# A change to a kernel

A Trainium2 kernel in Tile for eight cores. Each change is traced through the code before it is run; then its result is given, and at the end why.

## The inputs

From the reference program:

~~~python
kernel_name = 'mk_seq_postln_d1_jaxref_r4_e78b05'
~~~

The reference program's inputs, by name, type and shape, before any split over the cores:

~~~text
L0_attn_x: bfloat16 [2, 4096, 256]
L0_attn_w_q: bfloat16 [256, 256]
L0_attn_w_k: bfloat16 [256, 256]
L0_attn_w_v: bfloat16 [256, 256]
L0_attn_g_q: bfloat16 [16]
L0_attn_g_k: bfloat16 [16]
L0_attn_w_o: bfloat16 [256, 256]
L0_attn_b_o: bfloat16 [256]
L0_attn_gamma: bfloat16 [256]
L0_attn_beta: bfloat16 [256]
L0_ffn_w_gate: bfloat16 [704, 256]
L0_ffn_w_up: bfloat16 [704, 256]
L0_ffn_w_down: bfloat16 [256, 704]
~~~

## The kernel

This version passes the check below. Lines that stand in the diff are not repeated here, as marked.

~~~python
# ... lines 1 to 5 stand in the diff
I32 = mybir.dt.int32
# ... lines 7 to 24 stand in the diff
        mp = es.enter_context(tc.sbuf_pool(name="mod", bufs=6))
# ... lines 26 to 114 stand in the diff
        wdT = cp.tile([128, 6, 256], B, name="wdT")
        late = {}
        def rsqrt(dst, src, n, tag):
            t1 = wk.tile([128, n], F, name="rs1", tag="rs1" + tag)
            t2 = wk.tile([128, n], F, name="rs2", tag="rs2" + tag)
            V.tensor_scalar(t1[:].bitcast(I32), src.bitcast(I32), 1, None, ALU.logical_shift_right)
            V.tensor_scalar(t1[:].bitcast(I32), t1[:].bitcast(I32), -1.0, float(0x5F3759DF), ALU.mult, ALU.add)
            for it in range(3):
                V.tensor_tensor(t2[:], t1[:], t1[:], ALU.mult)
                V.scalar_tensor_tensor(t2[:], t2[:], -0.5, src, ALU.mult, ALU.mult)
                V.scalar_tensor_tensor(dst if it == 2 else t1[:], t2[:], 1.5, t1[:], ALU.add, ALU.mult)
        def ln_stats(src, n, tag):
            st = wk.tile([128, n, 6], F, name="st", tag="st" + tag)
            mv = wk.tile([128, n, 2], F, name="mv", tag="mv" + tag)
            for i in range(n):
# ... lines 130 to 146 stand in the diff
            V.tensor_reduce(am[:], g3(src), axis=AX.X, op=ALU.max, apply_absolute_value=True)
# ... lines 148 to 262 stand in the diff
                    r = 128 if i < 5 else 64
# ... lines 264 to 312 stand in the diff
                T.transpose(ph[0:r, i, :], hq[:, 128 * i : 128 * i + r], idb[:])
# ... lines 314 to 404 stand in the diff
~~~

## The check

Each version is built for the chip and then run in the instruction-level simulator with its race detector on. The run must end, and the outputs must be finite and agree with the reference within bounds. A version can fail by a data race, a semaphore race, a deadlock, NaN or inf, wrong values, a read of memory that it has not written, or a refusal by the build. The simulator fills memory that was never written with NaN and refuses most reads of bytes that still belong to an earlier tile. Tile gives a tile its slot at its first write; tiles of one tag take their slots in the order in which the code first writes them, while other ready work may be reordered; a deadlock over slots is found when the kernel is built.

## Change 1, to the kernel above

~~~diff
--- before.py
+++ after.py
@@ -1,5 +1,6 @@
 import concourse.bass as bass
 from concourse import mybir
+from contextlib import ExitStack
 F = mybir.dt.float32
 B = mybir.dt.bfloat16
 H = mybir.dt.float16
@@ -7,18 +8,76 @@
 ACTF = mybir.ActivationFunctionType
 ALU = mybir.AluOpType
 AX = mybir.AxisListType
+ET = mybir.EngineType
 SHARP = 15.0
 THR = 0.27
 NT = 32
-NG = 44
+MAGIC = 1.5 * 2.0**22
+CHUNKS = ((0, 512), (512, 384), (896, 128))
+SEGS = 4
+class Sched:
+    def __init__(self):
+        self.now = 0.0
+        self.free = dict(dve=0.0, pool=0.0, pe=0.0, act=0.0)
+        self.pm = [0.0, 0.0]
+        self.tasks = []
+    def add(self, gen, name=None):
+        self.tasks.append([gen, 0.0, 0, name])
+        return self.tasks[-1]
+    def _issue(self, t):
+        need = t[2]
+        start = max(self.now, t[1])
+        try:
+            chain, nxt = next(t[0])
+        except StopIteration:
+            self.tasks.remove(t)
+            return
+        if need:
+            start = max(start, self.pm[0])
+        for e, c in chain:
+            start = max(start, self.free[e]) + c
+            self.free[e] = start
+            start += 0.15
+        if need:
+            self.pm.pop(0)
+            self.pm.append(start)
+        t[1] = start
+        t[2] = nxt
+    def step(self, dt, act=True):
+        lim = 1.0
+        n = 0
+        progress = True
+        while progress and n < 4:
+            progress = False
+            for t in list(self.tasks):
+                if t[1] > self.now + 0.1:
+                    continue
+                if t[2] and self.pm[0] > self.now + 0.1:
+                    continue
+                if self.free["dve"] > self.now + lim or self.free["pe"] > self.now + 0.5:
+                    break
+                self._issue(t)
+                n += 1
+                progress = True
+                break
+        self.now += dt
+        self.free["pe"] = max(self.free["pe"], self.now)
+    def drain(self, until=None):
+        while self.tasks and (until is None or until in self.tasks):
+            best = None
+            for k, t in enumerate(self.tasks):
+                r = max(t[1], self.pm[0] if t[2] else 0.0)
+                r = max(r, self.now)
+                if best is None or r < best[0] - 1e-9:
+                    best = (r, t)
+            self.now = max(self.now, best[0])
+            self._issue(best[1])
 def input_shard_spec():
     return {"L0_attn_x": ("core_a", None, None)}
 def kernel(tc, ins, outs):
     nc = tc.nc
-    x = ins["L0_attn_x"]
     out = outs[0]
     V, S, G, T = nc.vector, nc.scalar, nc.gpsimd, nc.tensor
-    from contextlib import ExitStack
     with ExitStack() as es:
         cp = es.enter_context(tc.sbuf_pool(name="const", bufs=1))
         wk = es.enter_context(tc.sbuf_pool(name="work", bufs=2))
@@ -26,89 +85,103 @@
         psS = es.enter_context(tc.psum_pool(name="psS", bufs=2))
         psA = es.enter_context(tc.psum_pool(name="psA", bufs=2))
         psM = es.enter_context(tc.psum_pool(name="psM", bufs=2))
-        pid = nc.sync.partition_id()
-        xo = cp.tile([128, 8, 256], B, name="xo")
-        xs = x[0, :, :]
-        for c in range(2):
-            nc.sync.dma_start(
-                out=xo[:, 4 * c : 4 * c + 4, :],
-                in_=xs[bass.ds((pid % 4) * 1024 + 512 * c, 512), :].rearrange("(t p) d -> p t d", p=128),
-            )
+        es.enter_context(tc.manual_schedule(engines={ET.PE, ET.Activation, ET.DVE, ET.Pool, ET.SP}))
+        xs = ins["L0_attn_x"][0, :, :]
         xb = cp.tile([128, NT, 256], B, name="xb", tag="big")
-        xsv = xs.rearrange("(t p) d -> p t d", p=128)
         wraw = cp.tile([128, 3, 2, 256], B, name="wraw")
-        for i, n in enumerate(("q", "k", "v")):
-            nc.scalar.dma_start(out=wraw[:, i], in_=ins["L0_attn_w_" + n][:, :].rearrange("(k p) n -> p k n", p=128))
-        for b in range(8):
-            nc.sync.dma_start(out=xb[:, 4 * b : 4 * b + 4, :], in_=xsv[:, 4 * b : 4 * b + 4, :])
         gam = cp.tile([128, 2], B, name="gam")
         bet = cp.tile([128, 2], B, name="bet")
-        nc.scalar.dma_start(out=gam[:], in_=ins["L0_attn_gamma"][:].rearrange("(k p) -> p k", p=128))
-        nc.scalar.dma_start(out=bet[:], in_=ins["L0_attn_beta"][:].rearrange("(k p) -> p k", p=128))
-        gqk = cp.tile([128, 2], B, name="gqk")
-        for h in range(8):
-            nc.gpsimd.dma_start(out=gqk[16 * h : 16 * h + 16, 0:1], in_=ins["L0_attn_g_q"][:].unsqueeze(1))
-            nc.gpsimd.dma_start(out=gqk[16 * h : 16 * h + 16, 1:2], in_=ins["L0_attn_g_k"][:].unsqueeze(1))
+        grow = cp.tile([128, 2, 16], B, name="grow")
+        bo = cp.tile([128, 256], B, name="bo")
         wo = cp.tile([128, 4, 256], B, name="wo")
-        V.memset(wo[:], 0.0)
-        wov = ins["L0_attn_w_o"][:, :].rearrange("(b j e d) n -> j d b e n", b=2, j=4, e=2, d=16)
-        for j in range(4):
-            for b in range(2):
-                nc.scalar.dma_start(out=wo[32 * j : 32 * j + 16, 2 * b : 2 * b + 2, :], in_=wov[j, :, b])
-        bo = cp.tile([128, 256], B, name="bo")
-        nc.scalar.dma_start(out=bo[:], in_=ins["L0_attn_b_o"][:].unsqueeze(0).to_broadcast((128, 256)))
         wgr = cp.tile([128, 2, 6, 256], B, name="wgr", tag="s8")
         wdr = cp.tile([128, 2, 704], B, name="wdr")
-        G.memset(wgr[64:128, :, 5, :], 0.0)
-        for i, n in enumerate(("gate", "up")):
-            w = ins["L0_ffn_w_" + n]
-            nc.gpsimd.dma_start(out=wgr[:, i, 0:5, :], in_=w[0:640, :].rearrange("(t p) d -> p t d", p=128))
-            nc.gpsimd.dma_start(out=wgr[0:64, i, 5, :], in_=w[640:704, :])
-        nc.gpsimd.dma_start(out=wdr[:], in_=ins["L0_ffn_w_down"][:, :].rearrange("(t p) d -> p t d", p=128))
+        xo = cp.tile([128, 8, 256], B, name="xo")
+        def load_xb(b, eng):
+            eng.dma_start(out=xb[:, 4 * b : 4 * b + 4, :], in_=xs[512 * b : 512 * b + 512, :].rearrange("(p t) d -> p t d", t=4))
+        def load_w(i, n, eng):
+            eng.dma_start(out=wraw[:, i], in_=ins["L0_attn_w_" + n][:, :].rearrange("(k p) n -> p k n", p=128))
+        load_xb(0, S)
+        load_w(1, "k", S)
+        S.dma_start(out=gam[:], in_=ins["L0_attn_gamma"][:].rearrange("(k p) -> p k", p=128))
+        S.dma_start(out=bet[:], in_=ins["L0_attn_beta"][:].rearrange("(k p) -> p k", p=128))
+        load_w(0, "q", S)
+        load_w(2, "v", S)
+        for i, n in enumerate(("q", "k")):
+            S.dma_start(out=grow[:, i, :], in_=ins["L0_attn_g_" + n][:].unsqueeze(0).to_broadcast((128, 16)))
+        pid = nc.sync.partition_id()
+        def load_xo(q0, nq, eng):
+            nt = nq // 128
+            eng.dma_start(
+                out=xo[:, q0 // 128 : q0 // 128 + nt, :],
+                in_=xs[bass.ds((pid % 4) * 1024 + q0, nq), :].rearrange("(p t) d -> p t d", t=nt),
+            )
+        load_xo(*CHUNKS[0], nc.sync)
+        for b in range(1, 8):
+            load_xb(b, nc.sync)
+        wov = ins["L0_attn_w_o"][:, :].rearrange("(b j e d) n -> j d b e n", b=2, j=4, e=2, d=16)
+        for c in CHUNKS[1:]:
+            load_xo(*c, nc.sync)
+        nc.sync.dma_start(out=bo[:], in_=ins["L0_attn_b_o"][:].unsqueeze(0).to_broadcast((128, 256)))
         idf = cp.tile([128, 128], F, name="idf")
         G.memset(idf[:], 0.0)
         G.affine_select(out=idf[:], in_=idf[:], compare_op=ALU.not_equal, fill=1.0, base=0, pattern=[[-1, 128]], channel_multiplier=1)
+        bm = cp.tile([128, 8], F, name="bm")
+        G.memset(bm[:], 1.0)
+        G.affine_select(out=bm[:], in_=bm[:], compare_op=ALU.is_ge, fill=0.0, base=0, pattern=[[-16, 8]], channel_multiplier=1)
+        G.affine_select(out=bm[:], in_=bm[:], compare_op=ALU.is_ge, fill=0.0, base=15, pattern=[[16, 8]], channel_multiplier=-1)
         idb = cp.tile([128, 128], B, name="idb")
         idh = cp.tile([128, 128], H, name="idh")
         V.tensor_copy(idb[:], idf[:])
         V.tensor_copy(idh[:], idf[:])
-        bm = cp.tile([128, 8], F, name="bm")
-        G.memset(bm[:], 1.0)
-        G.affine_select(out=bm[:], in_=bm[:], compare_op=ALU.is_ge, fill=0.0, base=0, pattern=[[-16, 8]], channel_multiplier=1)
-        G.affine_select(out=bm[:], in_=bm[:], compare_op=ALU.is_ge, fill=0.0, base=15, pattern=[[16, 8]], channel_multiplier=-1)
-        gqf = cp.tile([128, 2], F, name="gqf")
-        V.tensor_copy(gqf[:], gqk[:])
+        Vp = cp.tile([128, NT, 16, 32], B, name="Vp")
+        for t in range(8):
+            G.memset(Vp[:, 4 * t : 4 * t + 4, :, 16:32].bitcast(F) if False else Vp[:, 4 * t : 4 * t + 4, :, 16:32], 0.0)
+        G.memset(wo[:], 0.0)
+        G.memset(wgr[64:128, :, 5, :], 0.0)
+        for j in range(4):
+            for b in range(2):
+                nc.sync.dma_start(out=wo[32 * j : 32 * j + 16, 2 * b : 2 * b + 2, :], in_=wov[j, :, b])
+        for i, n in enumerate(("gate", "up")):
+            w = ins["L0_ffn_w_" + n]
+            nc.sync.dma_start(out=wgr[:, i, 0:5, :], in_=w[0:640, :].rearrange("(t p) d -> p t d", p=128))
+            nc.sync.dma_start(out=wgr[0:64, i, 5, :], in_=w[640:704, :])
+        nc.sync.dma_start(out=wdr[:], in_=ins["L0_ffn_w_down"][:, :].rearrange("(t p) d -> p t d", p=128))
+        mk = cp.tile([128, 2], F, name="mk")
+        gamf = cp.tile([128, 2], F, name="gamf")
+        wqk = cp.tile([128, 2, 2, 256], B, name="wqk")
+        betb = cp.tile([128, 2, 128], B, name="betb")
+        bias = cp.tile([128, 2, 256], F, name="bias")
         Gk = cp.tile([128, 8], H, name="Gk")
-        V.tensor_scalar(Gk[:], bm[:], gqf[:, 1:2], None, ALU.mult)
-        gqm = cp.tile([128, 8], F, name="gqm")
-        V.tensor_scalar(gqm[:], bm[:], gqf[:, 0:1], None, ALU.mult)
         Gq = cp.tile([128, 2, 4, 32], H, name="Gq")
-        mk = cp.tile([128, 2], F, name="mk")
-        for e in range(2):
-            src = gqm[:].rearrange("p (j e) -> p j e", e=2)[:, :, e : e + 1]
-            V.tensor_copy(Gq[:, e], src.to_broadcast((128, 4, 32)))
-            V.tensor_reduce(mk[:, e : e + 1], bm[:].rearrange("p (j e) -> p j e", e=2)[:, :, e], axis=AX.X, op=ALU.add)
-        ebias = cp.tile([128, 1], F, name="ebias")
-        V.memset(ebias[:], -2.0 * SHARP * THR)
-        gamf = cp.tile([128, 2], F, name="gamf")
-        V.tensor_copy(gamf[:], gam[:])
-        wqk = cp.tile([128, 2, 2, 256], B, name="wqk")
-        for i in range(2):
+        def consts1():
+            V.tensor_copy(gamf[:], gam[:])
+            for i in (1, 0):
+                for k in range(2):
+                    V.tensor_scalar(wqk[:, i, k, :], wraw[:, i, k, :], gamf[:, k : k + 1], None, ALU.mult)
             for k in range(2):
-                V.tensor_scalar(wqk[:, i, k, :], wraw[:, i, k, :], gamf[:, k : k + 1], None, ALU.mult)
-        betb = cp.tile([128, 2, 128], B, name="betb")
-        for k in range(2):
-            V.tensor_copy(betb[:, k, :], bet[:, k : k + 1].to_broadcast((128, 128)))
-        bias = cp.tile([128, 2, 256], F, name="bias")
-        pb = psM.tile([128, 512], F, name="pm", tag="pm")
-        for i in range(2):
-            for k in range(2):
-                T.matmul(pb[:, 256 * i : 256 * i + 256], lhsT=betb[:, k, :], rhs=wraw[:, i, k, :], start=(k == 0), stop=(k == 1))
-        V.tensor_copy(bias[:], pb[:].rearrange("p (i n) -> p i n", i=2))
+                V.tensor_copy(betb[:, k, :], bet[:, k : k + 1].to_broadcast((128, 128)))
+            pb = psM.tile([128, 512], F, name="pm", tag="pm")
+            for i in (1, 0):
+                for k in range(2):
+                    T.matmul(pb[:, 256 * i : 256 * i + 256], lhsT=betb[:, k, :], rhs=wraw[:, i, k, :], start=(k == 0), stop=(k == 1))
+            V.tensor_copy(bias[:], pb[:].rearrange("p (i n) -> p i n", i=2))
+            for e in range(2):
+                V.tensor_reduce(mk[:, e : e + 1], bm[:].rearrange("p (j e) -> p j e", e=2)[:, :, e], axis=AX.X, op=ALU.add)
+            m16 = wk.tile([128, 16], F, name="m16", tag="m16")
+            V.tensor_reduce(m16[:], idf[:].rearrange("p (h d) -> p d h", h=8), axis=AX.X, op=ALU.add)
+            gqf = cp.tile([128, 2], F, name="gqf")
+            for i in range(2):
+                g1 = wk.tile([128, 16], F, name="g1", tag="g1")
+                V.tensor_tensor(g1[:], grow[:, i, :], m16[:], ALU.mult)
+                V.tensor_reduce(gqf[:, i : i + 1], g1[:], axis=AX.X, op=ALU.add)
+            V.tensor_scalar(Gk[:], bm[:], gqf[:, 1:2], None, ALU.mult)
+            gqm = cp.tile([128, 8], F, name="gqm")
+            V.tensor_scalar(gqm[:], bm[:], gqf[:, 0:1], None, ALU.mult)
+            for e in range(2):
+                src = gqm[:].rearrange("p (j e) -> p j e", e=2)[:, :, e : e + 1]
+                V.tensor_copy(Gq[:, e], src.to_broadcast((128, 4, 32)))
         kT = cp.tile([128, 2, 4096], H, name="kT")
-        Vp = cp.tile([128, NT, 16, 32], B, name="Vp")
-        for t in range(4):
-            G.memset(Vp[:, 8 * t : 8 * t + 8, :, 16:32], 0.0)
         qm = cp.tile([128, 2, 2, 1024], H, name="qm")
         gq = cp.tile([128, 4, 1024], B, name="gq")
         wgT = cp.tile([128, 2, 2, 704], B, name="wgT")
@@ -130,17 +203,18 @@
                 V.bn_stats(st[:, i, :], src[i])
             for i in range(n):
                 V.bn_aggr(mv[:, i, :], st[:, i, :])
+            return mv
+        def ln_rstd(mv, n, tag):
             ve = wk.tile([128, n], F, name="ve", tag="ve" + tag)
             V.tensor_scalar(ve[:], mv[:, :, 1], 1e-5, None, ALU.add)
             rs = wk.tile([128, n], F, name="rstd", tag="rstd" + tag)
             rsqrt(rs[:], ve[:], n, "ln" + tag)
-            return mv, rs
-        MAGIC = 1.5 * 2.0**22
-        def quant(dst, src, ng, tag):
+            return rs
+        def quant(dst, src, ng):
             n = ng * 16
-            am = wk.tile([128, ng], F, name="am", tag="am" + tag)
-            sc = wk.tile([128, ng], F, name="scl", tag="scl" + tag)
-            inv = wk.tile([128, ng], F, name="inv", tag="inv" + tag)
+            am = wk.tile([128, ng], F, name="am", tag="am")
+            sc = wk.tile([128, ng], F, name="scl", tag="scl")
+            inv = wk.tile([128, ng], F, name="inv", tag="inv")
             a = wk.tile([128, n], F, name="qa", tag="qa")
             p = wk.tile([128, n], F, name="qp", tag="qp")
             g3 = lambda ap: ap.rearrange("p (g k) -> p g k", k=16)
@@ -148,115 +222,128 @@
             V.tensor_scalar(sc[:], am[:], (1.0 + 2.0**-22) / 6.0, 1e-12, ALU.mult, ALU.max)
             V.reciprocal(inv[:], sc[:])
             V.tensor_tensor(g3(a[:]), g3(src), inv[:].unsqueeze(2).to_broadcast((128, ng, 16)), ALU.mult)
+            u = n / 960.0
+            yield [("dve", 2 * u + 0.3 + ng * 0.0084)], 0
             V.tensor_scalar(p[:].bitcast(I32), a[:].bitcast(I32), 0x7F800000, None, ALU.bitwise_and)
             V.tensor_scalar(p[:], p[:], 1.0, MAGIC, ALU.max, ALU.mult)
             V.tensor_tensor(a[:], a[:], p[:], ALU.add)
+            yield [("dve", 2 * u + 0.3)], 0
             V.tensor_tensor(a[:], a[:], p[:], ALU.subtract)
             V.tensor_tensor(g3(dst), g3(a[:]), sc[:].unsqueeze(2).to_broadcast((128, ng, 16)), ALU.mult)
-        def proj_block(src, is_q, b4):
-            mv, rs = ln_stats([src[:, i, :] for i in range(4)], 4, "p")
+            yield [("dve", 2 * u + 0.2)], 0
+        def transpose_in(src, nt, tagp):
+            pz = psM.tile([128, 2, 512], B, name="pz", tag="pm")
+            for i in range(nt):
+                for k in range(2):
+                    T.transpose(pz[:, k, 128 * i : 128 * i + 128], src[:, i, 128 * k : 128 * k + 128], idb[:])
+            zT = wk.tile([128, 2, 512], B, name="zT", tag=tagp)
+            V.tensor_copy(zT[:, :, : 128 * nt], pz[:, :, : 128 * nt])
+            return zT
+        def proj(src, nt, is_q, tok0, fast=False):
+            n = 128 * nt
+            mv = ln_stats([src[:, i, :] for i in range(nt)], nt, "p")
+            yield [("dve", 0.42 * nt)], 0
+            rs = ln_rstd(mv, nt, "p")
             z = wk.tile([128, 4, 256], B, name="z", tag="z")
-            for i in range(4):
+            for i in range(nt):
                 V.tensor_scalar(z[:, i, :], src[:, i, :], mv[:, i, 0:1], rs[:, i : i + 1], ALU.subtract, ALU.mult)
-            yield
-            pz = psM.tile([128, 2, 512], B, name="pz", tag="pm")
-            for i in range(4):
-                for k in range(2):
-                    T.transpose(pz[:, k, 128 * i : 128 * i + 128], z[:, i, 128 * k : 128 * k + 128], idb[:])
-            zT = wk.tile([128, 2, 512], B, name="zT", tag="zT")
-            V.tensor_copy(zT[:], pz[:])
-            yield
+            yield [("dve", 1.2 + 0.27 * nt)], 1
+            zT = transpose_in(z, nt, "zT")
+            yield [("pe", 0.11 * nt), ("dve", 0.12 + 0.13 * nt)], 0 if is_q else 1
             if not is_q:
-                px = psM.tile([128, 2, 512], B, name="px", tag="pm")
-                for i in range(4):
+                xT = transpose_in(src, nt, "xT")
+                yield [("pe", 0.11 * nt), ("dve", 0.12 + 0.13 * nt)], 1
+            w = 0 if is_q else 1
+            for b in range(2):
+                cs = slice(128 * b, 128 * b + 128)
+                pk = psM.tile([128, 4, 128], F, name="pk", tag="pm")
+                for i in range(nt):
                     for k in range(2):
-                        T.transpose(px[:, k, 128 * i : 128 * i + 128], src[:, i, 128 * k : 128 * k + 128], idb[:])
-                xT = wk.tile([128, 2, 512], B, name="xT", tag="xT")
-                V.tensor_copy(xT[:], px[:])
-                yield
-            w = 0 if is_q else 1
-            kb = wk.tile([128, 4, 256], F, name="kb", tag="kb")
-            for hf in range(2):
-                pk = psM.tile([128, 2, 256], F, name="pk", tag="pm")
-                for i in range(2):
-                    for k in range(2):
-                        T.matmul(pk[:, i, :], lhsT=zT[:, k, 256 * hf + 128 * i : 256 * hf + 128 * i + 128], rhs=wqk[:, w, k, :], start=(k == 0), stop=(k == 1))
-                V.tensor_tensor(kb[:, 2 * hf : 2 * hf + 2, :], pk[:], bias[:, w : w + 1, :].to_broadcast((128, 2, 256)), ALU.add)
-                yield
-            sq = wk.tile([128, 4, 256], F, name="sq", tag="sq", bufs=1)
-            G.tensor_tensor(sq[:], kb[:], kb[:], ALU.mult)
-            yield
-            n2 = wk.tile([128, 64], F, name="n2", tag="n2")
-            V.tensor_reduce(n2[:], sq[:].rearrange("p t (h d) -> p (t h) d", d=16), axis=AX.X, op=ALU.add)
-            V.tensor_scalar(n2[:], n2[:], 1e-24, None, ALU.max)
-            rn = wk.tile([128, 64], F, name="rn", tag="rn")
-            rsqrt(rn[:], n2[:], 64, "n")
-            yield
-            kh = wk.tile([128, 4, 256], H, name="kh", tag="kh")
-            G.tensor_tensor(kh[:].rearrange("p t (h d) -> p (t h) d", d=16), kb[:].rearrange("p t (h d) -> p (t h) d", d=16), rn[:].unsqueeze(2).to_broadcast((128, 64, 16)), ALU.mult)
-            yield
-            pt = psM.tile([128, 2, 512], H, name="pt", tag="pm")
-            for i in range(4):
-                for k in range(2):
-                    T.transpose(pt[:, k, 128 * i : 128 * i + 128], kh[:, i, 128 * k : 128 * k + 128], idh[:])
-            tok = slice(512 * b4, 512 * b4 + 512)
-            if not is_q:
-                V.tensor_copy(kT[:, :, tok], pt[:])
-                yield
-                pg = psM.tile([128, 4, 16], F, name="pg", tag="pm")
-                for i in range(4):
-                    for b in range(2):
-                        T.matmul(pg[:, i, 8 * b : 8 * b + 8], lhsT=kT[:, b, 512 * b4 + 128 * i : 512 * b4 + 128 * i + 128], rhs=Gk[:], start=True, stop=True)
-                gk = wk.tile([128, 4, 16], F, name="gk", tag="gk")
-                S.activation(gk[:], pg[:], ACTF.Sigmoid)
-                V.tensor_scalar(gk[:], gk[:], 0.75, 0.25, ALU.mult, ALU.add)
-                yield
-                for hf in range(2):
-                    pv = psM.tile([128, 2, 256], F, name="pv", tag="pm")
-                    for i in range(2):
+                        T.matmul(pk[:, i, :], lhsT=zT[:, k, 128 * i : 128 * i + 128], rhs=wqk[:, w, k, cs], start=(k == 0), stop=(k == 1))
+                kb = wk.tile([128, 4, 128], F, name="kb", tag="kb")
+                V.tensor_tensor(kb[:, :nt], pk[:, :nt], bias[:, w : w + 1, cs].to_broadcast((128, nt, 128)), ALU.add)
+                yield [("pe", 0.11 * nt), ("dve", 0.12 + 0.14 * nt)], 0
+                sq = wk.tile([128, 4, 128], F, name="sq", tag="sq")
+                if fast:
+                    S.activation(sq[:, :nt], kb[:, :nt], ACTF.Square)
+                    yield [("act", 0.2 + 0.11 * nt)], 0
+                else:
+                    G.tensor_tensor(sq[:, :nt], kb[:, :nt], kb[:, :nt], ALU.mult)
+                    yield [("pool", 0.1 + 0.29 * nt)], 0
+                n2 = wk.tile([128, 32], F, name="n2", tag="n2")
+                rn = wk.tile([128, 32], F, name="rn", tag="rn")
+                nh = 8 * nt
+                hd = lambda ap: ap.rearrange("p t (h d) -> p (t h) d", d=16)
+                V.tensor_reduce(n2[:, :nh], hd(sq[:, :nt]), axis=AX.X, op=ALU.add)
+                V.tensor_scalar(n2[:, :nh], n2[:, :nh], 1e-24, None, ALU.max)
+                rsqrt(rn[:, :nh], n2[:, :nh], nh, "n")
+                yield [("dve", 0.06 + 0.14 * nt + 1.3)], 0
+                kh = wk.tile([128, 4, 128], H, name="kh", tag="kh")
+                eng = V if fast else G
+                eng.tensor_tensor(hd(kh[:, :nt]), hd(kb[:, :nt]), rn[:, :nh].unsqueeze(2).to_broadcast((128, nh, 16)), ALU.mult)
+                yield ([("dve", 0.1 + 0.14 * nt)] if fast else [("pool", 0.1 + 0.29 * nt)]), 1
+                pt = psM.tile([128, 512], H, name="pt", tag="pm")
+                for i in range(nt):
+                    T.transpose(pt[:, 128 * i : 128 * i + 128], kh[:, i, :], idh[:])
+                if is_q:
+                    for e in range(2):
+                        V.tensor_scalar(qm[:, b, e, tok0 : tok0 + n], pt[:, :n], mk[:, e : e + 1], None, ALU.mult)
+                    yield [("pe", 0.06 * nt), ("dve", 0.25 + 0.28 * nt)], 1 if b == 0 else 0
+                else:
+                    V.tensor_copy(kT[:, b, tok0 : tok0 + n], pt[:, :n])
+                    yield [("pe", 0.06 * nt), ("dve", 0.12 + 0.07 * nt)], 1
+                    pg = psM.tile([128, 4, 8], F, name="pg", tag="pm")
+                    for i in range(nt):
+                        T.matmul(pg[:, i, :], lhsT=kT[:, b, tok0 + 128 * i : tok0 + 128 * i + 128], rhs=Gk[:], start=True, stop=True)
+                    gk = wk.tile([128, 4, 8], F, name="gk", tag="gk")
+                    S.activation(gk[:, :nt], pg[:, :nt], ACTF.Sigmoid)
+                    V.tensor_scalar(gk[:, :nt], gk[:, :nt], 0.75, 0.25, ALU.mult, ALU.add)
+                    yield [("pe", 0.03 * nt), ("act", 0.2), ("dve", 0.1)], 1
+                    pv = psM.tile([128, 4, 128], F, name="pv", tag="pm")
+                    for i in range(nt):
                         for k in range(2):
-                            T.matmul(pv[:, i, :], lhsT=xT[:, k, 256 * hf + 128 * i : 256 * hf + 128 * i + 128], rhs=wraw[:, 2, k, :], start=(k == 0), stop=(k == 1))
-                    t0 = 4 * b4 + 2 * hf
-                    for i in range(2):
-                        V.tensor_tensor(
-                            Vp[:, t0 + i, :, 0:16],
-                            pv[:, i, :].rearrange("p (h d) -> p h d", d=16),
-                            gk[:, 2 * hf + i, :].unsqueeze(2).to_broadcast((128, 16, 16)),
-                            ALU.mult,
-                        )
-                    yield
-            else:
-                qh = wk.tile([128, 2, 512], H, name="qh", tag="qh")
-                V.tensor_copy(qh[:], pt[:])
+                            T.matmul(pv[:, i, :], lhsT=xT[:, k, 128 * i : 128 * i + 128], rhs=wraw[:, 2, k, cs], start=(k == 0), stop=(k == 1))
+                    t0 = tok0 // 128
+                    V.tensor_tensor(
+                        Vp[:, t0 : t0 + nt, 8 * b : 8 * b + 8, 0:16],
+                        pv[:, :nt].rearrange("p t (h d) -> p t h d", d=16),
+                        gk[:, :nt].unsqueeze(3).to_broadcast((128, nt, 8, 16)),
+                        ALU.mult,
+                    )
+                    done.add((tok0 // 512, b))
+                    yield [("pe", 0.11 * nt), ("dve", 0.12 + 0.14 * nt)], 1 if b == 0 else 0
+        done = set()
+        def gateq(q0, nq):
+            yield [], 1
+            for b in range(2):
                 for e in range(2):
-                    V.tensor_scalar(qm[:, :, e, tok], qh[:], mk[:, e : e + 1], None, ALU.mult)
-                yield
-                for b in range(2):
-                    for e in range(2):
-                        pg = psM.tile([128, 512], F, name="pgq", tag="pm")
-                        T.matmul(pg[:], lhsT=Gq[:, e].rearrange("p j d -> p (j d)"), rhs=qh[:, b, :], start=True, stop=True)
-                        sg = wk.tile([128, 512], F, name="sg", tag="sg")
-                        S.activation(sg[:], pg[:], ACTF.Sigmoid)
-                        V.tensor_scalar(gq[:, 2 * b + e, tok], sg[:], 0.75, 0.25, ALU.mult, ALU.add)
-                        yield
+                    pg = psM.tile([128, 512], F, name="pgq", tag="pm")
+                    T.matmul(pg[:, :nq], lhsT=Gq[:, e].rearrange("p j d -> p (j d)"), rhs=qm[:, b, e, q0 : q0 + nq], start=True, stop=True)
+                    sg = wk.tile([128, 512], F, name="sg", tag="sg")
+                    S.activation(sg[:, :nq], pg[:, :nq], ACTF.Sigmoid)
+                    V.tensor_scalar(gq[:, 2 * b + e, q0 : q0 + nq], sg[:, :nq], 0.75, 0.25, ALU.mult, ALU.add)
+                    yield [("pe", 0.25), ("act", 0.5), ("dve", 0.4)], 1
+            done.add(("gq", q0))
+        def seq(*gens):
+            for g in gens:
+                yield from g
         def weight_prep():
             wgq = cp.tile([128, 2, 6, 256], B, name="wgq", tag="s6")
             for i in range(2):
                 for t in range(0, 6, 2):
-                    quant(wgq[:, i, t : t + 2, :].rearrange("p t d -> p (t d)"), wgr[:, i, t : t + 2, :].rearrange("p t d -> p (t d)"), 32, "w")
-                    yield
+                    yield from quant(wgq[:, i, t : t + 2, :].rearrange("p t d -> p (t d)"), wgr[:, i, t : t + 2, :].rearrange("p t d -> p (t d)"), 32)
+                yield [], 1
                 for k in range(2):
                     pw = psM.tile([128, 768], B, name="pw", tag="pm")
                     for t in range(6):
                         T.transpose(pw[:, 128 * t : 128 * t + 128], wgq[:, i, t, 128 * k : 128 * k + 128], idb[:])
                     V.tensor_copy(wgT[:, i, k, :], pw[:, 0:704])
-                    yield
+                    yield [("pe", 0.33), ("dve", 0.6)], 1
             wdq = cp.tile([128, 2, 704], B, name="wdq")
             for t in range(2):
-                quant(wdq[:, t, 0:352], wdr[:, t, 0:352], 22, "w2")
-                yield
-                quant(wdq[:, t, 352:704], wdr[:, t, 352:704], 22, "w2")
-                yield
+                yield from quant(wdq[:, t, 0:352], wdr[:, t, 0:352], 22)
+                yield from quant(wdq[:, t, 352:704], wdr[:, t, 352:704], 22)
+            yield [], 1
             for t in range(2):
                 pw = psM.tile([128, 6, 128], B, name="pw2", tag="pm")
                 for i in range(6):
@@ -264,49 +351,53 @@
                     T.transpose(pw[0:r, i, :], wdq[:, t, 128 * i : 128 * i + r], idb[:])
                 V.tensor_copy(wdT[:, 0:5, 128 * t : 128 * t + 128], pw[:, 0:5, :])
                 V.tensor_copy(wdT[0:64, 5, 128 * t : 128 * t + 128], pw[0:64, 5, :])
-                yield
+                yield [("pe", 0.33), ("dve", 0.8)], 1
             xr = late["xr"] = cp.tile([128, 8, 256], F, name="xr", tag="s8")
             for i in range(8):
                 G.tensor_tensor(xr[:, i, :], xo[:, i, :], bo[:], ALU.add)
+                yield [("pool", 0.65)], 0
         def ffn_tile(fz, q0, ti, yo, yi):
+            yield [], 1
             po = psM.tile([128, 256], F, name="po", tag="pm")
             for g in range(4):
                 T.matmul(po[:], lhsT=fz[:, g, 128 * ti : 128 * ti + 128], rhs=wo[:, g, :], start=(g == 0), stop=(g == 3))
             y = wk.tile([128, 256], F, name="y", tag="y")
             V.tensor_tensor(y[:], po[:], late["xr"][:, q0 // 128 + ti, :], ALU.add)
-            yield
-            mv, rs = ln_stats([y[:]], 1, "a")
+            mv = ln_stats([y[:]], 1, "a")
+            yield [("pe", 0.45), ("dve", 0.9)], 0
+            rs = ln_rstd(mv, 1, "a")
             x1 = wk.tile([128, 256], F, name="x1", tag="x1")
             V.tensor_scalar(x1[:], y[:], mv[:, 0, 0:1], rs[:, 0:1], ALU.subtract, ALU.mult)
-            yield
+            yield [("dve", 1.4)], 0
             xq = wk.tile([128, 256], B, name="xq", tag="xq")
-            quant(xq[:], x1[:], 16, "x")
-            yield
+            yield from quant(xq[:], x1[:], 16)
+            yield [], 1
             px = psM.tile([128, 2, 128], B, name="pxq", tag="pm")
             for k in range(2):
                 T.transpose(px[:, k, :], xq[:, 128 * k : 128 * k + 128], idb[:])
             xqT = wk.tile([128, 2, 128], B, name="xqT", tag="xqT")
             V.tensor_copy(xqT[:], px[:])
-            yield
-            h = wk.tile([128, 704], F, name="h", tag="h", bufs=1)
+            yield [("pe", 0.15), ("dve", 0.3)], 1
+            h = wk.tile([128, 704], F, name="h", tag="h", bufs=2)
             for hf in range(2):
                 fs = slice(352 * hf, 352 * hf + 352)
                 pgt = psM.tile([128, 352], F, name="pgt", tag="pm")
-                put = psM.tile([128, 352], F, name="put", tag="pm")
                 for k in range(2):
                     T.matmul(pgt[:], lhsT=xqT[:, k, :], rhs=wgT[:, 0, k, fs], start=(k == 0), stop=(k == 1))
-                for k in range(2):
-                    T.matmul(put[:], lhsT=xqT[:, k, :], rhs=wgT[:, 1, k, fs], start=(k == 0), stop=(k == 1))
                 sg = wk.tile([128, 352], F, name="sgf", tag="sg")
                 S.activation(sg[:], pgt[:], ACTF.Sigmoid)
                 V.tensor_tensor(sg[:], pgt[:], sg[:], ALU.mult)
+                yield [("pe", 0.35), ("act", 0.4), ("dve", 0.5)], 1
+                put = psM.tile([128, 352], F, name="put", tag="pm")
+                for k in range(2):
+                    T.matmul(put[:], lhsT=xqT[:, k, :], rhs=wgT[:, 1, k, fs], start=(k == 0), stop=(k == 1))
                 V.tensor_tensor(h[:, fs], put[:], sg[:], ALU.mult)
-                yield
+                yield [("pe", 0.35), ("dve", 0.5)], 1 if hf == 0 else 0
             hq = wk.tile([128, 704], B, name="hq", tag="hq")
             for hf in range(2):
                 fs = slice(352 * hf, 352 * hf + 352)
-                quant(hq[:, fs], h[:, fs], 22, "w2")
-                yield
+                yield from quant(hq[:, fs], h[:, fs], 22)
+            yield [], 1
             ph = psM.tile([128, 6, 128], B, name="ph", tag="pm")
             for i in range(6):
                 r = 128 if i < 5 else 64
@@ -314,91 +405,108 @@
             hT = wk.tile([128, 6, 128], B, name="hT", tag="hT")
             V.tensor_copy(hT[:, 0:5, :], ph[:, 0:5, :])
             V.tensor_copy(hT[0:64, 5, :], ph[0:64, 5, :])
-            yield
+            yield [("pe", 0.35), ("dve", 0.8)], 1
             pd = psM.tile([128, 256], F, name="pd", tag="pm")
             for i in range(6):
                 r = 128 if i < 5 else 64
                 T.matmul(pd[:], lhsT=hT[0:r, i, :], rhs=wdT[0:r, i, :], start=(i == 0), stop=(i == 5))
             y2 = wk.tile([128, 256], F, name="y2", tag="y2")
             V.tensor_tensor(y2[:], pd[:], x1[:], ALU.add)
-            yield
-            mv, rs = ln_stats([y2[:]], 1, "b")
+            mv = ln_stats([y2[:]], 1, "b")
+            yield [("pe", 0.65), ("dve", 0.9)], 0
+            rs = ln_rstd(mv, 1, "b")
             V.tensor_scalar(yo[:, yi, :], y2[:], mv[:, 0, 0:1], rs[:, 0:1], ALU.subtract, ALU.mult)
-            yield
+            yield [("dve", 1.4)], 0
         ov = out[:, :, :].rearrange("b (s n) d -> (b s) n d", s=4)
-        def send(yo, every, q0, n, cc, recv):
-            cc.remote_dma_broadcast_einops(every[:], yo[:], remote_sem=recv, repeat="R p f -> S p R f")
-            cc.wait_inc(recv, 16, acquire=[every[:]])
         def post(fz, q0, nq):
             nt = nq // 128
             yo = cp.tile([128, nt, 256], B, name=f"yo{q0}", tag="yo")
             every = cp.tile([128, 8, nt * 256], B, name=f"ev{q0}", tag="big")
-            for ti in range(nt):
-                yield from ffn_tile(fz, q0, ti, yo, ti)
+            gens = [ffn_tile(fz, q0, ti, yo, ti) for ti in range(nt)]
+            yield from seq(*gens)
             with tc.collective(replica_groups=[list(range(8))], shared_outs=[every[:]], sems=1) as cc:
                 (recv,) = cc.sems
                 cc.remote_dma_broadcast_einops(every[:], yo[:].rearrange("p t d -> p (t d)"), remote_sem=recv, repeat="R p f -> S p R f")
                 cc.wait_inc(recv, 16, acquire=[every[:]])
             for r in range(8):
-                eng = nc.sync if r % 2 == 0 else nc.gpsimd
-                eng.dma_start(
-                    out=ov[r, q0 : q0 + nq, :].rearrange("(t p) d -> p t d", p=128),
+                nc.sync.dma_start(
+                    out=ov[r, q0 : q0 + nq, :].rearrange("(p t) d -> p t d", t=nt),
                     in_=every[:, r, :].rearrange("p (t d) -> p t d", d=256),
                 )
-            yield
-        def run(g):
-            for _ in g:
-                pass
-        side = []
-        def advance(n):
-            while n > 0 and side:
-                try:
-                    next(side[0])
-                    n -= 1
-                except StopIteration:
-                    side.pop(0)
-        run(proj_block(xo[:, 0:4, :], True, 0))
-        run(proj_block(xb[:, 0:4, :], False, 0))
-        blocks = {b: proj_block(xb[:, 4 * b : 4 * b + 4, :], False, b) for b in range(1, 8)}
-        side += [blocks[b] for b in range(1, 8)]
-        side.append(proj_block(xo[:, 4:8, :], True, 1))
-        side.append(weight_prep())
-        chunks = [(0, 512), (512, 512)]
+            yield [], 0
+        sc = Sched()
+        consts1()
+        blocks = {}
+        kv0 = sc.add(proj(xb[:, 0:4, :], 4, False, 0, fast=True))
+        q0t = sc.add(proj(xo[:, 0:4, :], 4, True, 0, fast=True))
+        sc.drain(kv0)
+        sc.drain(q0t)
+        sc.add(gateq(*CHUNKS[0]))
+        for b in range(1, 8):
+            blocks[b] = sc.add(proj(xb[:, 4 * b : 4 * b + 4, :], 4, False, 512 * b))
+        for q0, nq in CHUNKS[1:]:
+            sc.add(seq(proj(xo[:, q0 // 128 : (q0 + nq) // 128, :], nq // 128, True, q0), gateq(q0, nq)))
+        sc.add(weight_prep())
         pend = []
-        fzs = {}
         def flush(keep):
             while len(pend) > keep:
                 pend.pop(0)()
-        for q0, nq in chunks:
-            fz = cp.tile([128, 4, nq], B, name=f"fz{q0}", tag="fz" if q0 == 0 else "s6")
-            for b in range(2):
-                for e in range(2):
-                    g = 2 * b + e
-                    acc = psA.tile([128, nq], F, name="acc", tag="acc")
-                    for t in range(NT):
-                        if q0 == 0 and g == 0:
-                            while t // 4 in blocks and blocks[t // 4] in side and side[0] is not blocks[t // 4]:
-                                advance(1)
-                            if t % 4 == 0 and t > 0:
-                                bl = blocks[t // 4]
-                                while bl in side:
-                                    advance(1)
-                        for jp in range(2):
-                            ps = psS.tile([128, 2, 512], F, name="ps", tag="ps")
+        def stream(q0, nq, g, tiles, acc):
+            b, e = g // 2, g % 2
+            per = 512 // nq if nq <= 256 else 1
+            w = per * nq
+            tl = list(tiles)
+            for s0 in range(0, len(tl), per):
+                ts = tl[s0 : s0 + per]
+                for t in ts:
+                    blk = t // 4
+                    while blk in blocks and (blk, b) not in done:
+                        assert blocks[blk] in sc.tasks
+                        sc.drain_one = None
+                        sc._force(blocks[blk])
+                for jp in range(2):
+                    ps = psS.tile([128, 2, 512], F, name="ps", tag="ps")
+                    for u, t in enumerate(ts):
+                        for jj in range(2):
+                            j = 2 * jp + jj
+                            T.matmul(ps[:, jj, nq * u : nq * u + nq], lhsT=kT[32 * j : 32 * j + 32, b, 128 * t : 128 * t + 128], rhs=qm[32 * j : 32 * j + 32, b, e, q0 : q0 + nq], start=True, stop=True)
+                    m = mp.tile([128, 2, 512], B, name="m", tag="m")
+                    S.activation(m[:, :, :w], ps[:, :, :w], ACTF.Sigmoid, bias=-2.0 * SHARP * THR, scale=2.0 * SHARP)
+                    def av(m=m, jp=jp, ts=ts, first=(s0 == 0), last=(s0 + per >= len(tl))):
+                        for u, t in enumerate(ts):
                             for jj in range(2):
                                 j = 2 * jp + jj
-                                T.matmul(ps[:, jj, :nq], lhsT=kT[32 * j : 32 * j + 32, b, 128 * t : 128 * t + 128], rhs=qm[32 * j : 32 * j + 32, b, e, q0 : q0 + nq], start=True, stop=True)
-                            m = mp.tile([128, 2, 512], B, name="m", tag="m")
-                            S.activation(m[:], ps[:], ACTF.Sigmoid, bias=ebias[:], scale=2.0 * SHARP)
-                            def av(m=m, jp=jp, t=t, b=b, e=e, acc=acc, nq=nq):
-                                for jj in range(2):
-                                    j = 2 * jp + jj
-                                    T.matmul(acc[32 * j : 32 * j + 32, :], lhsT=Vp[:, t, 8 * b + 2 * j + e, :], rhs=m[:, jj, :nq], start=(t == 0), stop=(t == NT - 1))
-                            pend.append(av)
-                            flush(2)
-                        advance(2 if (q0 == 0 and g == 0) else 1)
-                    flush(0)
-                    V.tensor_tensor(fz[:, g, :], acc[:], gq[:, g, q0 : q0 + nq], ALU.mult)
-            side.append(post(fz, q0, nq))
-        while side:
-            advance(1)
+                                T.matmul(acc[32 * j : 32 * j + 32, :nq], lhsT=Vp[:, t, 8 * b + 2 * j + e, :], rhs=m[:, jj, nq * u : nq * u + nq], start=(first and u == 0), stop=(last and u == per - 1))
+                    pend.append(av)
+                    if jp == 1:
+                        flush(2)
+                    sc.step(0.052 + 2 * w / 1200.0)
+            flush(0)
+        def _force(t):
+            sc.now = max(sc.now, t[1], sc.pm[0] if t[2] else 0.0)
+            sc._issue(t)
+        sc._force = _force
+        for ci, (q0, nq) in enumerate(CHUNKS):
+            fz = cp.tile([128, 4, nq], B, name=f"fz{q0}", tag="fz" if ci % 2 == 0 else "s6")
+            if ci == 0:
+                fa = cp.tile([128, 4, 512], F, name="fa")
+                per = NT // SEGS
+                for sg in range(SEGS):
+                    for g in range(4):
+                        acc = psA.tile([128, 512], F, name="acc", tag="acc")
+                        stream(q0, nq, g, range(per * sg, per * sg + per), acc)
+                        if sg == 0:
+                            V.tensor_copy(fa[:, g, :], acc[:])
+                        else:
+                            V.tensor_tensor(fa[:, g, :], acc[:], fa[:, g, :], ALU.add)
+                        sc.free["dve"] = max(sc.free["dve"], sc.now) + 0.65
+                        if sg == SEGS - 1:
+                            G.tensor_tensor(fz[:, g, :], fa[:, g, :], gq[:, g, q0 : q0 + nq], ALU.mult)
+            else:
+                for g in range(4):
+                    acc = psA.tile([128, 512], F, name="acc", tag="acc")
+                    stream(q0, nq, g, range(NT), acc)
+                    V.tensor_tensor(fz[:, g, :], acc[:, :nq], gq[:, g, q0 : q0 + nq], ALU.mult)
+                    sc.free["dve"] = max(sc.free["dve"], sc.now) + 0.65
+            sc.add(post(fz, q0, nq))
+        sc.drain()
~~~

### Trace

1. Hunks in order.
- Header: `Sched` and its simulated clock are added, with `CHUNKS = ((0, 512), (512, 384), (896, 128))` and `SEGS = 4`.
- Set-up: `tc.manual_schedule(engines={PE, Activation, DVE, Pool, SP})`; loads use `(p t)` order inside a chunk; new `grow`, `m16`; `gqk` and `ebias` go.
- `ln_stats` is split and `quant` becomes a generator with tags `am`, `scl`, `inv`, `qa`, `qp`.
- `proj` handles 128 columns at a time; PSUM tag `pm` (bufs 2), tags `zT`, `xT`, `kb`, `sq`, `kh`.
- `gateq` reads `qm` where `qh` was read.
- `weight_prep`, `ffn_tile` and `post` yield costs; `post` keeps `yo` (tag `yo`) and `every` (tag `big`) in `cp`, bufs=1.
- Main: `stream`, `_force`, `fa`, three chunks, `sc.drain()`.

2. Token order. Is it consistent? `load_xo` puts token q0 + p·nt + t at `xo[p, q0//128 + t]`. The output view `"(p t) d -> p t d", t=nt` inverts that, and `xr` uses the same index. Keys and values of a block come from the same `src`, so their order within a block cancels in the sum. Values hold.

3. `gqf`. `m16[p, d]` sums `idf[p, 16h + d]` over h, giving 1 where p % 16 = d. Multiplying by `grow` and reducing gives g[p % 16], which is what `gqk` held.

4. `gateq`. `Gq[:, e]` is nonzero only on rows of heads of parity e, and `qm[:, b, e]` is `pt` masked by `mk[:, e]` on those rows. The product equals the former one with `qh`.

5. Bias. `bias=-2.0 * SHARP * THR` replaces `ebias[:]` with the same number. The Trainium skill's ScalarE page gives immediates as legal for scale and bias.

6. `Vp[..., 16:32]` and the zero regions of `wo` and `wgr[64:128, :, 5]` are memset by Pool. The SP loads into `wo` follow in code, so the overlap is a tracked dependency. `fa` is written by `tensor_copy` at sg == 0 before any add.

7. PSUM `pm`. Does a generator hold a `pm` tile over a yield? `pz`, `pk`, `pt`, `pg`, `pv`, `pgt`, `put`, `ph` and `pd` are all read out by V or S before the next yield. Two slots are enough whatever the interleaving.

8. SBUF tiles that live over yields, bufs=2: `zT` and `xT` live from their copy to the b = 1 matmuls. A K block has about 26 µs of modelled latency and about 13 µs of DVE time, so three blocks in flight cannot be ruled out; the third `xT` copy on V would then wait for `pv` of the first, which needs later V work. Step priority favours older tasks, so the depth is uncertain. This stays possible, not shown.

9. Tiles of bufs=1 over yields: `yo`. Which `post` tasks can overlap? The line is `yo = cp.tile([128, nt, 256], B, name=f"yo{q0}", tag="yo")`. `yo512` is released only after the collective reads it, and that follows the third tile's `V.tensor_scalar(yo[:, yi, :], ...)`. If `post(fz896)` writes `yo896` on V before that, V stands still on itself. So the progress of `post512` when `post896` is added has to be counted.

10. Time available. Chunk 2 has nq = 128, `per` = 4, w = 512: 8 groups × 2 `jp` × 4 g = 64 calls of `sc.step(0.052 + 2 * w / 1200.0)`, 0.905 µs each, 58 µs in all. A task is issued only if `t[1] <= now + 0.1`, so each yield of cost c (plus 0.15 per link) rounds up to ceil((c − 0.1)/0.905) calls.

11. One `ffn_tile`, in calls: `po` 1.65 µs → 2; `x1` 1.55 → 2; `quant` of 16 groups 1.12, 0.98, 0.88 → 2, 1, 1; `pxq` 0.75 → 1; gate 1.70 → 2 and up 1.15 → 2, both twice → 8; `quant` of 22 groups 1.37, 1.18, 1.08 → 2, 2, 2, twice → 12; `ph` 1.45 → 2; `pd` 1.85 → 2; the `yo` write 1.55 → 2. The sum is 35 calls. Empty yields cost none.

12. Applied to `post512`, at best starting at the first call of chunk 2: the first tile ends after 35 calls, and 29 remain. In the second tile 9 + 8 + 12 = 29 calls reach the end of both `hq` quants. Left at `sc.drain()` are `ph`, `pd` and the `yo` write of the second tile, then the whole third tile, then the collective. The 0.65 added to `free["dve"]` per g, or an unfinished `post0`, only makes it later.

13. `drain` then picks the task with the smallest ready time: `if best is None or r < best[0] - 1e-9`. There is no priority for the older task beyond ties. `post896` has one tile and is ready at once; `post512` has three more working yields, about 4.9 µs, before its own last tile starts. Both run the same sequence over one modelled DVE and one `pm` list, so they alternate and `post896` keeps its lead. It reaches its `yo` write first.

14. Is that write blocked? `post896` first writes `yo896` at that instruction, and tag `yo` has one slot, held by `yo512` since its first tile. Release needs `cc.remote_dma_broadcast_einops` on `yo512`, which needs `yo512[:, 2, :]`, a V instruction traced later. VectorE is a strict FIFO in the Trainium skill's PSUM page, and `manual_schedule` names `ET.DVE`, read here as keeping the traced order. V waits for a slot that only later V work can free.

15. `post0` against `post512`: chunk 1 gives 256 calls of 0.692 µs, 177 µs, for four tiles of about 30 µs, so that pair seems clear if `weight_prep` ended in chunk 0. Chunk 0 offers 256 × 0.905 = 232 µs for about 165 µs of side DVE work, so `late["xr"]` should exist in time.

16. `fz896` shares tag `fz` with `fz0`; its first write, at the end of chunk 2's g = 0, comes after `post0`'s `po` matmuls by the same count. `big` follows `yo`: `ev896` needs `ev512` stored first, and it fails only behind the `yo` block.

17. Weighing. Values and initial writes hold. The `yo` slot cycle follows from a fixed count of 64 calls against 70 for two tiles, on the one schedule that the code computes; the three-deep `xT` cycle is only possible and ends the same way. The remaining doubt is the modelled order in `drain` and how the unseen `manual_schedule` treats V's order. The forecast is a slot deadlock found at the build.

Verdict before the run: it deadlocks (chance of passing: 24 in 100).

### Result

The version deadlocked.

~~~text
concourse.bass_interp.DeadlockException: Deadlock detected!
Tile zT_1151 (needed by I-1152, InstTensorCopy from kernel.py::240) is waiting for a slot of tag 'zT' (without tag= or offset=, a tile's tag is its name) of pool 'work' (bufs=2); all of that tag's slots are held by zT_915, zT_998.
If the tiles on a line above must be live at the same time, raise bufs= for their tag or give some of them another tag.
Core 0, ins I-1162, InstBNStats from kernel.py::203 deadlocked waiting for instruction I-1152, InstTensorCopy from kernel.py::240 to start in instruction I-1162
Core 0, ins I-1163, InstBNStats from kernel.py::203 deadlocked waiting for instruction I-1162, InstBNStats from kernel.py::203 to start in instruction I-1163
Core 0, ins I-1164, InstBNStats from kernel.py::203 deadlocked waiting for instruction I-1163, InstBNStats from kernel.py::203 to start in instruction I-1164
Core 0, ins I-1166, InstBNStatsAggregate from kernel.py::205 deadlocked waiting for instruction I-1162, InstBNStats from kernel.py::203 to complete in instruction I-1166
Core 0, ins I-1166, InstBNStatsAggregate from kernel.py::205 deadlocked waiting for instruction I-1165, InstBNStats from kernel.py::203 to start in instruction I-1166
Core 0, ins I-1167, InstBNStatsAggregate from kernel.py::205 deadlocked waiting for instruction I-1166, InstBNStatsAggregate from kernel.py::205 to start in instruction I-1167
Core 0, ins I-1168, InstBNStatsAggregate from kernel.py::205 d
~~~

## Trying a fix

Step 8 found it: `zT_915` and `zT_998` hold both slots of tag `zT`, `zT_1151` is a third `proj` task's, and VectorE stands at I-1152. `Sched` must bound open tasks, which also bounds `xT` and `kb`; serial posts also close the `yo` cycle of steps 9 to 14.

~~~diff
--- before.py
+++ after.py
@@ -25,4 +25,6 @@
         self.tasks.append([gen, 0.0, 0, name])
         return self.tasks[-1]
+    def window(self):
+        return [t for t in self.tasks if t[3] is None][:2] + [t for t in self.tasks if t[3] is not None][:1]
     def _issue(self, t):
         need = t[2]
@@ -50,5 +52,5 @@
         while progress and n < 4:
             progress = False
-            for t in list(self.tasks):
+            for t in self.window():
                 if t[1] > self.now + 0.1:
                     continue
@@ -66,5 +68,5 @@
         while self.tasks and (until is None or until in self.tasks):
             best = None
-            for k, t in enumerate(self.tasks):
+            for k, t in enumerate(self.window()):
                 r = max(t[1], self.pm[0] if t[2] else 0.0)
                 r = max(r, self.now)
@@ -445,7 +447,8 @@
         for b in range(1, 8):
             blocks[b] = sc.add(proj(xb[:, 4 * b : 4 * b + 4, :], 4, False, 512 * b))
+        qtasks = [None]
         for q0, nq in CHUNKS[1:]:
-            sc.add(seq(proj(xo[:, q0 // 128 : (q0 + nq) // 128, :], nq // 128, True, q0), gateq(q0, nq)))
-        sc.add(weight_prep())
+            qtasks.append(sc.add(seq(proj(xo[:, q0 // 128 : (q0 + nq) // 128, :], nq // 128, True, q0), gateq(q0, nq))))
+        serial = [None, sc.add(weight_prep(), "serial")]
         pend = []
         def flush(keep):
@@ -488,4 +491,7 @@
         sc._force = _force
         for ci, (q0, nq) in enumerate(CHUNKS):
+            if ci > 0:
+                sc.drain(qtasks[ci])
+                sc.drain(serial[ci])
             fz = cp.tile([128, 4, nq], B, name=f"fz{q0}", tag="fz" if ci % 2 == 0 else "s6")
             if ci == 0:
@@ -509,4 +515,4 @@
                     V.tensor_tensor(fz[:, g, :], acc[:, :nq], gq[:, g, q0 : q0 + nq], ALU.mult)
                     sc.free["dve"] = max(sc.free["dve"], sc.now) + 0.65
-            sc.add(post(fz, q0, nq))
+            serial.append(sc.add(post(fz, q0, nq), "serial"))
         sc.drain()
~~~

At most two `proj` tasks hold tiles; `_force` adds no third, because a segment of eight tiles needs two blocks. Posts run one by one after `weight_prep`, so `yo`, `big` and the `quant` tags are freed in order, and the drains cover `s6`, `fz` and `qm`. No buffer grows. The remaining risk is a second fault in later parts never simulated so far, such as the collective or the token order; passing is more likely. Chance of passing: 77 in 100.

The patched version passed the check.

The run confirms that no slot cycle and no other fault that the check finds remains; the patched version was not run on a chip. The patch cures the fault. It gives up a third open unnamed task, `gateq` included, and the overlap of `post` tasks. `weight_prep` may now start beside the first blocks. The drains and the serial lane were not tested alone.

## Why change 1 failed

The deciding rule, from the message and the code: a tag with two slots cannot serve a third tile when freeing a slot needs work behind that tile's first write on an engine that keeps the traced order.

The kernel before the change had the same two `zT` slots, but `next(side[0])` advanced one side generator until it ended before the next one began, so no two side projections were open together.

On a chip. The build stops while the instructions are being ordered, so no program exists and nothing reaches a chip.

The trace in hindsight. The forecast was right, but by a wrong leading cause: steps 9 to 14 and 17 put the `yo` slot first, while the build stopped at `zT`. Step 8 had the real mechanism, named for the third `xT` copy though the third `zT` copy is traced before it, and left it open; its depth guess decided the ranking. Step 17 is false in "the three-deep `xT` cycle is only possible": the same computed schedule fixes the depth, and a third projection met two full slots, at `zT`. The recount agrees with step 8's 26 and 13 µs, step 10's 64 calls and step 11's 35. The result settles the depth doubt and that V keeps traced order. Step 16's "`ev896` needs `ev512` stored first" does not fit the order of step 13: if `post896` leads, the first write of `ev896` is traced before that of `ev512`, so `ev896` does not wait for it. The `yo` cycle was never reached by a run; the patched version excludes it, since its one serial lane ends each `post` before the next starts.

To carry over. When a change interleaves generators in a fixed issue order, count, for every tile that lives over a yield, how many generators can hold it at once and compare that with its `bufs`, starting with the first one written.
